# A change to a kernel

A Trainium2 kernel in raw Bass. Each change is traced through the code before it is run; then its result is given, and at the end why.

## The inputs

From the reference program:

~~~python
kernel_name = 'mk_gnn_resnorm_d4_gnn_r16_f038f3'
~~~

The reference program's inputs, by name, type and shape:

~~~text
x: float32 [6250, 32]
src: int32 [200000]
dst: int32 [200000]
edge_attr_32: float32 [200000, 32]
edge_weight: float32 [200000]
L1_gnn_lin0_w: float32 [32, 32]
L1_gnn_lin0_b: float32 [32]
L1_gnn_en1_w: float32 [128, 32]
L1_gnn_en1_b: float32 [128]
L1_gnn_en2_w: float32 [1024, 128]
L1_gnn_en2_b: float32 [1024]
L1_gnn_conv_bias: float32 [32]
L1_gnn_gru_wih: float32 [96, 32]
L1_gnn_gru_whh: float32 [96, 32]
L1_gnn_gru_bih: float32 [96]
L1_gnn_gru_bhh: float32 [96]
L2_gnn_weight: float32 [32, 32]
L2_gnn_bias: float32 [32]
~~~

## The kernel

This version passes the check below. Parts that the changes do not touch are left out, as marked.

~~~python
from contextlib import ExitStack, contextmanager
import concourse.bass as bass
from concourse import mybir
from concourse.alu_op_type import AluOpType as ALU
F32 = mybir.dt.float32
BF16 = mybir.dt.bfloat16
F16 = mybir.dt.float16
I32 = mybir.dt.int32
U32 = mybir.dt.uint32
ACT = mybir.ActivationFunctionType
AX = mybir.AxisListType.X
P = 128
NODES, D, EDGES, K = 6250, 32, 200000, 128
EQ, ET = 125, 1600
NQ, NM = 98, 64
WN = 8
NC = NM // WN
NB, PW = 4, 16
HI, LO = 49, 16
NW = HI * LO
# ... lines 21 to 28 stand in the diff
GATE = 4 * D
META = 5
ROW = META + D
STEPS0, STEPS1, ALPHA, EPS = 3, 6, 0.9, 1e-5
ST, SBODIES = 16, 50
HT, HBODIES = 40, 20
RT = ET // 16
# ... lines 36 to 39 left out
def phase(nc, *names):
    with ExitStack() as ctx:
        sems = [ctx.enter_context(nc.semaphore(n)) for n in names]
        with nc.Block() as block:
            yield (block, *sems)
        nc.gpsimd.dma_reset()
        for s in sems:
            nc.gpsimd.sem_clear(s)
        nc.all_engine_barrier()
class Chain:
    def __init__(self, eng, sem, base=0):
        self.eng, self.sem, self.base, self.n = eng, sem, base, 0
    def __call__(self, ins):
# ... lines 53 to 64 stand in the diff
def hold(eng, sem):
    eng.sem_inc(sem, 1)
class Mem:
    pass
def load_nodes(sp, dst, dram, sem):
    sp.dma_start(dst[0:FULL, :], dram[0:FULL * NM, :].rearrange("(q m) f -> q (m f)", m=NM)).then_inc(sem, 16)
    sp.dma_start(dst[FULL:FULL + 1, 0:REST * D],
                 dram[FULL * NM:NODES, :].rearrange("(q m) f -> q (m f)", q=1)).then_inc(sem, 16)
# ... lines 73 to 75 left out
        def _(sp):
            sp.dma_start(m.src[:, :], src.rearrange("(q t) -> q t", t=ET)).then_inc(edges_in, 16)
            sp.dma_start(m.dst[:, :], dst.rearrange("(q t) -> q t", t=ET)).then_inc(edges_in, 16)
            sp.dma_start(m.wcol[:, :], weight.rearrange("(q t) -> q t", t=ET)).then_inc(edges_in, 16)
            sp.wait_ge(edges_in, 48)
        @block.gpsimd
        def _(pool):
            nc.gpsimd.iota(m.iota_i[:, :], [[1, NW]], base=0, channel_multiplier=0).then_inc(iotas, 1)
            nc.gpsimd.iota(m.pcol_i[:, :], [[1, 1]], base=0, channel_multiplier=1).then_inc(iotas, 1)
# ... lines 85 to 119 left out
def count_windows(nc, m):
    with phase(nc, "hots", "counted", "stored", "filled", "turned", "copied") as (
# ... lines 122 to 136 left out
        def _(pe):
            for k in range(8):
# ... lines 139 to 141 left out
                for j in range(4):
                    c = (k % 4) * 4 + j
                    mm = nc.tensor.transpose(m.ps_g[0:RT, k % 4, j * EQ:(j + 1) * EQ], digit[:, c * RT:(c + 1) * RT],
                                             m.ident[0:EQ, 0:EQ])
                mm.then_inc(turned, 1)
            for g in range(2):
                half = slice(g * P, (g + 1) * P)
                mm = nc.tensor.matmul(m.ps_count[:, half], m.zero_b[0:1, 0:HI], m.zero_b[0:1, 0:P],
                                      start=True, stop=False, skip_group_check=True)
            mm.then_inc(counted, 2)
            with pe.Fori(0, HBODIES) as i:
                for h in range(2):
                    pe.wait_ge(hots, i * 4 + h * 2 + 2)
                    for t in range(HT):
                        g = (h * HT + t) % ST
                        mm = nc.tensor.matmul(m.ps_count[:, g * LO:(g + 1) * LO], m.hot_hi[h][:, t, :],
                                              m.hot_lo[h][:, t, :], start=False, stop=False, skip_group_check=True)
                    mm.then_inc(counted, 1)
            for g in range(2):
                half = slice(g * P, (g + 1) * P)
                mm = nc.tensor.matmul(m.ps_count[:, half], m.zero_b[0:1, 0:HI], m.zero_b[0:1, 0:P],
# ... lines 163 to 165 left out
        def _(act):
            for k in range(8):
                act.wait_ge(turned, k + 1)
                nc.scalar.activation(m.rows_t[:, k, :], m.ps_g[0:RT, k % 4, 0:4 * EQ], ACT.Copy).then_inc(copied, 1)
# ... lines 170 to 184 left out
def place_windows(nc, m):
    with phase(nc, "placed", "scanned", "split_up", "numbered", "kept") as (
            block, placed, scanned, split_up, numbered, kept):
        @block.vector
        def _(dve):
# ... lines 190 to 200 left out
            dve.sem_inc(scanned, 1)
# ... lines 202 to 208 left out
            do(V.tensor_scalar_add(m.first[:, :], m.first[:, :], float(PAD)))
            for c in range(OC):
                do(V.tensor_scalar_add(m.tnum[:, :], m.pcol[:, :], float(OQ * c)))
                do(V.tensor_scalar(b[0:OQ, :], m.first[0:OQ, :], m.tnum[0:OQ, 0:1], None, ALU.is_le))
                do(V.tensor_reduce(m.begun[:, :], b[0:OQ, :], AX, ALU.add))
                do(V.tensor_tensor(m.row_of[:, c:c + 1], m.tnum[0:OQ, :], m.begun[:, :], ALU.subtract))
# ... lines 215 to 220 stand in the diff
                do(V.tensor_tensor(m.starts[:, g * LO:(g + 1) * LO], m.starts[:, (g - 1) * LO:g * LO],
                                   m.count[:, (g - 1) * LO:g * LO], ALU.add))
        @block.sync
        def _(sp):
            sp.wait_ge(scanned, 1)
            sp.dma_start(m.row_dram.unsqueeze(0), m.first_slot[0:1, :]).then_inc(split_up, 16)
# ... lines 227 to 237 stand in the diff
               "scat_a", "scat_b", "win_a", "win_b", "own", "win_ready", "held_sp", "held_pool") as (
            block, row_meta, hots, compared, based, added, taken, started, used, attr_a, attr_b, scat_a, scat_b,
            win_a, win_b, own, win_ready, held_sp, held_pool):
        attr_in, scattered, win_in = (attr_a, attr_b), (scat_a, scat_b), (win_a, win_b)
        @block.sync
        def _(sp):
            for i in peeled(sp, SBODIES):
                for h in range(2):
                    half = i * 2 + h
                    sp.wait_ge(compared, half * ST + ST)
                    hold(sp, held_sp)
                    sp.wait_ge(hots, half * 5 + 5)
                    hold(sp, held_sp)
                    part = bass.ds(half * ST * EQ, ST * EQ)
                    sp.dma_start(m.win_row[h], m.win_rows[part].unsqueeze(0).broadcast_to([EQ, ST * EQ])).then_inc(
                        win_in[h], 16)
                    sp.dma_start(m.whi_row[h], m.whi_rows[part].unsqueeze(0).broadcast_to([HI, ST * EQ])).then_inc(
# ... lines 255 to 257 left out
                    sp.dma_start(m.rows[h][:, :, META:ROW],
                                 attr_v[:, bass.ds(i * 2 * ST + h * ST, ST), :]).then_inc(attr_in[h], 16)
# ... lines 260 to 273 left out
        def _(dve):
# ... lines 275 to 297 left out
            def place(i, half, h):
# ... lines 299 to 329 left out
        def _(pe):
            mm = nc.tensor.matmul
# ... lines 332 to 335 left out
            with pe.Fori(0, SBODIES) as i:
                for h in range(2):
                    half = i * 2 + h
# ... lines 339 to 358 left out
        def _(act):
            with act.Fori(0, SBODIES) as i:
                for h in range(2):
                    act.wait_ge(added, i * 2 + h + 1)
                    nc.scalar.activation(m.start_sb[h], m.ps_start, ACT.Copy).then_inc(started, 1)
def unpack_rows(nc, m):
    slots_v = m.slots.rearrange("(s t) r -> s (t r)", t=TP)
    with phase(nc, "rows_a", "rows_b", "rows_c", "rows_d", "meta_kept", "masked", "degs", "deg_sb",
               "deg_out_a", "deg_out_b", "deg_out_c", "deg_out_d", "held_sp") as (block, *sems):
        rows_in, (meta_kept, masked, degs, deg_sb), deg_out, held_sp = sems[0:4], sems[4:8], sems[8:12], sems[12]
        @block.sync
        def _(sp):
            with sp.Fori(0, BODIES) as i:
                for h in range(L):
                    n = i * L + h
                    sp.wait_ge(meta_kept, n * 2 + 2)
                    hold(sp, held_sp)
                    sp.wait_ge(degs, n + 1)
                    hold(sp, held_sp)
                    sp.dma_start(m.rowin[h], slots_v[:, bass.ds(n * TC * ROW, TC * ROW)]).then_inc(rows_in[h], 16)
        @block.vector
        def _(dve):
            V = nc.vector
            dve.sem_inc(meta_kept, 2 * L)
            with dve.Fori(0, BODIES) as i:
                for h in range(L):
                    n = i * L + h
                    dve.wait_ge(rows_in[h], i * 16 + 16)
                    rows = m.rowin[h].rearrange("s (t r) -> s t r", r=ROW)
# ... lines 388 to 392 left out
                    V.tensor_tensor(m.mask[h], rows[:, :, 1].unsqueeze(2).broadcast_to([P, TC, WN]),
                                    m.node1[:, :].unsqueeze(1).broadcast_to([P, TC, WN]),
                                    ALU.is_equal).then_inc(masked, 1)
        @block.tensor
        def _(pe):
            pe.sem_inc(degs, L)
            with pe.Fori(0, BODIES) as i:
                for h in range(L):
                    n = i * L + h
                    rows = m.rowin[h].rearrange("s (t r) -> s t r", r=ROW)
                    pe.wait_ge(rows_in[h], i * 16 + 16)
                    pe.wait_ge(masked, n + 1)
# ... lines 405 to 410 left out
        def _(act):
            act.sem_inc(deg_sb, 2)
            for i in peeled(act, BODIES):
                for h in range(L):
# ... lines 415 to 417 left out
                    nc.scalar.activation(m.deg_s[h], m.ps_deg[h % 2], ACT.Copy).then_inc(deg_sb, 1)
                    act.wait_ge(deg_sb, n + 3)
                    act.dma_start(m.deg_dram[:, bass.ds(n * TC * WN, TC * WN)], m.deg_s[h]).then_inc(deg_out[h], 16)
# ... lines 421 to 428 stand in the diff
        @block.vector
        def _(dve):
            V = nc.vector
# ... lines 432 to 437 stand in the diff
                V.tensor_scalar(m.into[ch % 2], m.rows_f[0:OQ, :], m.row_of[:, ch:ch + 1], None,
                                ALU.is_equal).then_inc(placed, 1)
            dve.wait_ge(summed, OC)
            for b in range(4):
                V.tensor_copy(m.src_c[:, b * (JT // 4):(b + 1) * (JT // 4)],
                              m.ps_g[:, b, 0:JT // 4]).then_inc(moved, 1)
            dve.wait_ge(moved, 4)
        @block.tensor
        def _(pe):
            def turn_chunk(ch):
                if ch >= 2:
# ... lines 449 to 454 stand in the diff
                    turn_chunk(ch + 1)
                pe.wait_ge(turned_sb, ch + 1)
                pe.wait_ge(placed, ch + 1)
                for b in range(4):
                    mm = nc.tensor.matmul(m.ps_g[:, b, 0:JT // 4], m.src_turned[ch % 2],
                                          m.into[ch % 2][:, b * (JT // 4):(b + 1) * (JT // 4)],
                                          start=(ch == 0), stop=(ch == OC - 1))
                mm.then_inc(summed, 1)
        @block.scalar
        def _(act):
            for ch in range(OC):
                act.wait_ge(turned, ch + 1)
                if ch >= 2:
                    act.wait_ge(summed, ch - 1)
                nc.scalar.activation(m.src_turned[ch % 2], m.ps_s2[ch % 2][0:OQ, 0:P], ACT.Copy).then_inc(turned_sb, 1)
def owner_of(own, c):
    return own.rearrange("t (q c) -> t c q", c=NC)[:, c, :]
def own_tiles(nc, m, dve, own, named, used):
    for ch in range(OC):
        if ch >= 2:
            dve.wait_ge(used, ch - 1)
        nc.vector.tensor_scalar(own[ch % 2], m.iota[0:OQ, :], m.win_of[:, ch:ch + 1], None, ALU.is_equal).then_inc(named, 1)
def node_degrees(nc, m):
    with phase(nc, "deg_in", "named", "summed", "copied", "rooted", "own") as (
            block, deg_in, named, summed, copied, rooted, own):
        @block.sync
        def _(sp):
            for j in range(3):
                sp.dma_start(m.deg_t[:, :, j * WN:(j + 1) * WN],
                             m.deg_dram[j, :].rearrange("(ch t n) -> t ch n", t=OQ, n=WN)).then_inc(deg_in, 16)
        @block.tensor
        def _(pe):
            pe.wait_ge(deg_in, 48)
            for ch in range(OC):
                pe.wait_ge(named, ch + 1)
                for c in range(NC):
                    mm = nc.tensor.matmul(m.ps_degree[:, c * 3 * WN:(c + 1) * 3 * WN], owner_of(m.own_e[ch % 2], c),
                                          m.deg_t[:, ch, :], start=(ch == 0 and c == 0), stop=(ch == OC - 1),
                                          skip_group_check=True)
                mm.then_inc(summed, 1)
        @block.vector
        def _(dve):
# ... lines 497 to 499 left out
            dve.wait_ge(summed, OC)
# ... lines 501 to 508 left out
            dve.sem_inc(copied, 1)
# ... lines 510 to 514 left out
        def _(act):
            act.wait_ge(copied, 1)
            nc.scalar.activation(m.deg_w, m.deg_w, ACT.Sqrt, scale=2.0 ** 30).then_inc(rooted, 1)
            for x in (m.inv_self, m.inv_in, m.inv_out):
                nc.scalar.activation(x, x, ACT.Sqrt).then_inc(rooted, 1)
def rows_of_batch(nc, m, i, h, q):
    first = h * TC + q * TS
    table = bass.at_runtime_partition(m.row_at[0:1, first:first + TS], i)
    _, rows = nc.values_load_multi_w_load_instructions(
# ... lines 524 to 541 stand in the diff
                            f(i, i * L + h - lag, h - lag)
                        elif not is_first(i):
                            f(i - 1, i * L + h - lag, h - lag + L)
            if tail is not None:
                tail()
            for late in range(max(lag for _, lag in steps)):
                for f, lag in steps:
                    if lag > late:
                        h = L + late - lag
# ... lines 551 to 623 stand in the diff
            pe.sem_inc(summed, L)
            pe.sem_inc(folded, L)
# ... lines 626 to 632 stand in the diff
                    s = mm(m.ps_s[:, a, :, :], m.xs[h][:, a * P:(a + 1) * P], m.mask[h][:, 4 * a:4 * a + 4, :],
                           start=True, stop=True)
                s.then_inc(summed, 1)
            def group(matmuls, pair):
                for x in matmuls:
                    d, j = x // 4, x % 4
                    last = mm(m.ps_pj[D * j:D * (j + 1), :], m.en2[:, x, :], m.g[pair][:, x, :, :],
                              start=(d == 0), stop=(d == D // 4 - 1))
                return last
            def outer(i, n, h):
                pe.wait_ge(eh_in[h % 2], i * 32 + h // 2 * 16 + 16)
                for u in range(U):
                    if u % (U // 2) == 0:
                        pe.wait_ge(made, 2 * n + u // (U // 2) + 1 + 2 * L)
                    pe.wait_ge(g_sb, n * U + u + 1)
# ... lines 648 to 651 left out
                    o.then_inc(g_done, 1)
                    if is_first(i) and h < 2:
                        continue
                    if u == U // 2 - 1:
                        if h % 2 == 0:
                            pe.wait_ge(g_sb, n * U + 4)
                            pe.wait_ge(pj_sb, n + 2)
                        first = (h % 2) * D // 2
                        last = group(range(first, first + D // 2), 1 - h // 2)
                        if h % 2 == 1:
                            last.then_inc(grouped, 2)
            def last_group():
                pe.wait_ge(g_sb, BODIES * L * U + 4)
                pe.wait_ge(pj_sb, BODIES * L + 2)
                group(range(D), 1).then_inc(grouped, 2)
            def fold(i, n, h):
                pe.wait_ge(s_sb, n * 4 + 5)
                pe.wait_ge(pj_sb, n - h % 2 + 6)
                pe.wait_ge(out_sb, n + 1)
                mm(m.ps_out, m.pj[h // 2][:, (h % 2) * P:(h % 2 + 1) * P], m.fold, start=True, stop=False)
                mm(m.ps_out, m.s[h], after, start=False, stop=True).then_inc(folded, 1)
            skewed(pe, (fold, 4), (sum_rows, 0), (outer, 0), tail=last_group)
        @block.scalar
        def _(act):
            copy = ACT.Copy
            act.sem_inc(s_sb, 1)
            act.sem_inc(out_sb, 1)
            act.sem_inc(g_sb, 4)
            act.sem_inc(pj_sb, 4)
            def copy_sums(i, n, h):
                act.wait_ge(summed, n + 1 + L)
                act.wait_ge(folded, n + 1)
                for j in range(4):
# ... lines 685 to 696 stand in the diff
                act.wait_ge(grouped, n + 5)
                act.wait_ge(folded, n - 3 + L)
                nc.scalar.activation(m.pj[h // 2], m.ps_pj, copy).then_inc(pj_sb, 2)
            def store(i, n, h):
                act.wait_ge(folded, n + 1 + L)
                wait_after_first(act, stored[h], i * 16)
# ... lines 703 to 709 stand in the diff
    GT, GJ = 16 * TC, 16 * JC
    per = 2 if weight is not None else 1
    with phase(nc, "idx_a", "idx_b", "idx_c", "idx_d", "got_a", "got_b", "got_c", "got_d", "put_a", "put_b", "put_c",
               "put_d", "in_a", "in_b", "in_c", "in_d", "st_a", "st_b", "st_c", "st_d", "masked", "summed", "s_sb",
               "folded", "out_sb", "landed", "held_sp", "held_pool", "attr_a", "attr_b", "eh_a", "eh_b", "unpacked", "turned",
               "turned_sb", "encoded", "biased", "relu") as (block, *sems):
        idx_in, got, put, loaded, stored = (sems[4 * k:4 * k + 4] for k in range(5))
        masked, summed, s_sb, folded, out_sb, landed, held_sp, held_pool = sems[20:28]
        attr_in, eh_out, (unpacked, turned, turned_sb, encoded, biased, relu) = sems[28:30], sems[30:32], sems[32:38]
        slots_v = m.slots.rearrange("(s t) r -> s (t r)", t=TP)
        def skewed(eng, *steps, bodies=BODIES):
# ... lines 721 to 733 left out
        def _(pool):
            for i in peeled(pool, JBODIES):
                for h in range(L):
                    pool.wait_ge(idx_in[h], i * 16 + 16)
                    wait_after_first(pool, put[h], i * 16)
# ... lines 739 to 746 left out
        def _(act):
            def prefetch(i, n, h):
                wait_after_first(act, got[h], i * GJ)
                act.dma_start(m.idx[h], m.src_c[:, bass.ds(n * JC, JC)]).then_inc(idx_in[h], 16)
            def keep(i, n, h):
                act.wait_ge(got[h], i * GJ + GJ)
                act.dma_start(m.xg_dram[:, bass.ds(n * JC * D, JC * D)], m.xg[h]).then_inc(put[h], 16)
                act.wait_ge(put[h], i * 16 + 16)
                act.sem_inc(landed, 1)
            skewed(act, (prefetch, 0), (keep, 2), bodies=JBODIES)
        @block.sync
        def _(sp):
            def fetch(i, n, h):
                for q in range(2):
                    rows = rows_of_batch(nc, m, i, h, q)
# ... lines 762 to 769 left out
            def store(i, n, h):
# ... lines 771 to 792 left out
        def _(dve):
# ... lines 794 to 796 left out
            def meta(n, word):
                return m.meta_t[:, bass.ds(n * TC * 3, TC * 3)].rearrange("s (t r) -> s t r", r=3)[:, :, word]
# ... lines 799 to 806 left out
            def copy_sums(i, n, h):
                dve.wait_ge(summed, n + 1 + L)
                dve.wait_ge(folded, n + 1)
                for j in range(4):
                    rows = slice(D * j, D * (j + 1))
# ... lines 812 to 846 left out
        def _(pe):
            mm = nc.tensor.matmul
# ... lines 849 to 880 left out
def add_tiles(nc, m):
    with phase(nc, "parts_a", "parts_b", "parts_c", "parts_d", "named", "agg") as (block, *sems):
# ... lines 883 to 885 left out
        def _(sp):
            parts = m.part_dram.rearrange("(ch t n) o -> t ch (n o)", t=OQ, n=WN)
            for j in range(4):
                a, b = bounds[j], bounds[j + 1]
                sp.dma_start(m.parts[:, a:b, :], parts[:, a:b, :]).then_inc(parts_in[j], 16)
        @block.vector
        def _(dve):
            own_tiles(nc, m, dve, m.own_p, named, agg)
        @block.tensor
        def _(pe):
            for ch in range(OC):
                if ch in bounds:
                    pe.wait_ge(parts_in[bounds.index(ch)], 16)
                pe.wait_ge(named, ch + 1)
                for c in range(NC):
                    mm = nc.tensor.matmul(m.agg_of[c], owner_of(m.own_p[ch % 2], c), m.parts[:, ch, :],
                                          start=(ch == 0 and c % 2 == 0), stop=(ch == OC - 1),
                                          skip_group_check=True)
                mm.then_inc(agg, 1)
            pe.wait_ge(agg, OC)
def by_node(x, rows=NM):
    return x.unsqueeze(2).broadcast_to([NQ, rows, D])
def by_feature(x, rows=NM):
# ... lines 909 to 912 left out
    V = nc.vector
# ... lines 914 to 934 left out
        def _(dve):
            do = Chain(dve, cleared)
            for t in (m.x, m.en1, m.lin0, m.gru_i, m.gru_h):
                do(nc.vector.memset(t, 0.0))
# ... lines 939 to 946 left out
            def spread(x, rows, times):
                return x.unsqueeze(0).unsqueeze(0).broadcast_to([rows, times, x.shape[0]])
# ... lines 949 to 969 left out
        def _(dve):
            do = Chain(dve, own)
            V = nc.vector
            do(V.tensor_tensor(m.gate_b[:, 0:2 * D], m.bias_i[:, 0:2 * D], m.bias_h[:, 0:2 * D], ALU.add))
            do(V.tensor_copy(m.gate_b[:, 2 * D:3 * D], m.bias_i[:, 2 * D:3 * D]))
            do(V.tensor_copy(m.gate_b[:, 3 * D:GATE], m.bias_h[:, 2 * D:3 * D]))
# ... lines 976 to 979 left out
            def _(dve):
                do = Chain(dve, own)
                do(nc.vector.tensor_tensor(feats(m.y), feats(src), by_node(m.inv_w), ALU.mult))
                dve.sem_inc(ready, 1)
            @block.sync
            def _(sp):
                store_nodes(sp, m, m.y, ready, stored)
# ... lines 987 to 1004 left out
            def _(sp):
                store_nodes(sp, m, m.y, ready, stored)
# ... lines 1007 to 1015 left out
        def _(dve):
            layer_norm(nc, m, Chain(dve, own), to_act, from_act, m.x, m.h)
        @block.scalar
        def _(act):
            root_for_norm(nc, m, act, to_act, from_act)
def turn(nc, m, pe, x, out_i, turned, turned_sb):
    for c in range(NB):
# ... lines 1023 to 1025 left out
        for j in range(4):
            mm = nc.tensor.transpose(m.ps_s2[s % 2][:, j * NQ:(j + 1) * NQ], x[:, (4 * c + j) * P:(4 * c + j + 1) * P],
# ... lines 1028 to 1035 left out
def first_state(nc, m):
    with phase(nc, "turned", "turned_sb", "out_ps", "biased", "ready", "stored") as (
            block, turned, turned_sb, out_ps, biased, ready, stored):
        @block.tensor
        def _(pe):
            turn(nc, m, pe, m.x, 0, turned, turned_sb)
            pe.wait_ge(turned_sb, NB)
            for c in range(NB):
                for j in range(4):
                    mm = nc.tensor.matmul(m.agg[c][:, j * P:(j + 1) * P], m.turned_m[:, 4 * c + j, :], m.lin0,
                                          start=True, stop=True)
            mm.then_inc(out_ps, 1)
        @block.scalar
        def _(act):
            copy_turned(nc, m, act, m.turned_m, 0, turned, turned_sb)
            act.wait_ge(biased, NB)
            nc.scalar.activation(m.h, m.h, ACT.Relu).then_inc(ready, 1)
        @block.vector
        def _(dve):
            dve.wait_ge(out_ps, 1)
            for c in range(NB):
                nc.vector.tensor_tensor(feats(m.h[:, c * PW * D:(c + 1) * PW * D]), feats(m.agg[c]),
                                        by_feature(m.lin0_b, PW), ALU.add).then_inc(biased, 1)
        @block.sync
        def _(sp):
            store_nodes(sp, m, m.h, ready, stored)
# ... lines 1062 to 1112 left out
        def _(sp):
            store_nodes(sp, m, m.h, ready, stored)
# ... lines 1115 to 1124 left out
        def _(dve):
            Chain(dve, own)(nc.vector.tensor_tensor(feats(m.y), feats(m.x), by_node(by), ALU.mult))
            dve.sem_inc(ready, 1)
        @block.sync
        def _(sp):
            store_nodes(sp, m, m.y, ready, stored)
# ... lines 1131 to 1136 left out
        def _(dve):
            V = nc.vector
            do = Chain(dve, own)
            for c in range(NB):
                do(V.tensor_tensor(feats(m.h[:, c * PW * D:(c + 1) * PW * D]), feats(m.agg[c]),
                                   by_node(m.inv_in[:, c * PW:(c + 1) * PW], PW), ALU.mult))
            do(V.tensor_tensor(feats(m.h), feats(m.h), by_feature(m.b2), ALU.add))
            do(V.tensor_scalar_max(m.h, m.h, 0.0))
# ... lines 1145 to 1151 left out
        def _(dve):
            V = nc.vector
            do = Chain(dve, own)
            for c in range(NB):
                part = slice(c * PW * D, (c + 1) * PW * D)
                do(V.tensor_tensor(m.h[:, part], m.agg[c], m.y[:, part], ALU.add))
            do(V.tensor_tensor(feats(m.h), feats(m.h), by_node(m.inv_self), ALU.mult))
    norm_phase(nc, m)
def store_result(nc, m, out):
    with phase(nc, "stored") as (block, stored):
        @block.sync
        def _(sp):
            sp.dma_start(out[0:FULL * NM, :].rearrange("(q m) f -> q (m f)", m=NM),
                         m.x[0:FULL, :]).then_inc(stored, 16)
            sp.dma_start(out[FULL * NM:NODES, :].rearrange("(q m) f -> q (m f)", q=1),
                         m.x[FULL:FULL + 1, 0:REST * D]).then_inc(stored, 16)
            sp.wait_ge(stored, 32)
def build(nc, x, src, dst, attr, weight, w, out):
    m = Mem()
    with ExitStack() as whole:
        def make(stack):
            def sb(name, shape, dt=F32, halves=0):
                if halves:
                    return [stack.enter_context(nc.sbuf_tensor(f"sb_{name}{i}", shape, dt))[:] for i in range(halves)]
                return stack.enter_context(nc.sbuf_tensor(f"sb_{name}", shape, dt))[:]
            return sb
        sb = make(whole)
        dram = lambda name, shape, dt=F32: nc.dram_tensor(name, shape, dt, kind="Internal").ap()
        m.slots = dram("slots", [P * TP, ROW])
        m.eh_dram = dram("eh", [P, TP * K])
        m.node_dram = dram("node_rows", [NQ * NM, D])
        m.part_dram = dram("parts", [TP * WN, D])
# ... lines 1184 to 1190 stand in the diff
        m.ps_g = banks4
        m.agg = [banks4[0:NQ, c, :] for c in range(NB)]
        m.agg_of = [banks4[0:NQ, c // 2, (c % 2) * WN * D:(c % 2 + 1) * WN * D] for c in range(NC)]
        m.ps_pair = [banks4[:, b, :].rearrange("k (t i n) -> k t i n", t=2, n=WN) for b in range(4)]
        m.ps_s = banks_s[:, 0, 0:TC * WN].rearrange("p (a j n) -> p a j n", j=4, n=WN)
# ... lines 1196 to 1198 left out
        m.mask_ps = [banks_p[:, 1, h * TC * WN:(h + 1) * TC * WN].rearrange("p (t n) -> p t n", n=WN) for h in range(L)]
        m.ps_p2 = [banks_p[0:NQ, h, :] for h in range(2)]
        m.ps_count = banks_s[0:HI, 0, 0:ST * LO]
        m.ps_src = banks_s[0:NQ, 1, 0:NM]
        m.ps_base = [banks4[0:EQ, b, 0:ST * LO] for b in range(2)]
        m.ps_start = banks4[0:HI, 2, 0:ST * LO]
# ... lines 1205 to 1213 stand in the diff
        m.deg_w, m.positive, m.inv_w, m.inv_self, m.inv_in, m.inv_out, m.stat = (
            sb(n, [NQ, NM]) for n in ("deg_w", "positive", "inv_w", "inv_self", "inv_in", "inv_out", "stat"))
        with ExitStack() as setup:
            sb = make(setup)
            m.win, m.whi, m.wlo, m.shi, m.slo = (sb(n, [EQ, ET]) for n in ("win", "whi", "wlo", "shi", "slo"))
            m.meta = sb("meta", [EQ, ET * META])
            m.pcol = sb("pcol", [P, 1])
            m.before = sb("before", [P, P])
            m.zero_b = sb("zero_b", [1, P], BF16)
            m.count, m.starts, m.total = sb("count", [HI, ST * LO]), sb("starts", [HI, ST * LO]), sb("total", [HI, LO])
            m.zeros = sb("zeros", [P, OQ * ROW])
            with ExitStack() as stage:
                sb = make(stage)
                m.src, m.dst, m.tmp_i, m.key_i = (sb(n, [EQ, ET], I32) for n in ("src", "dst", "tmp_i", "key_i"))
                m.wcol = sb("wcol", [EQ, ET])
                m.iota_i, m.pcol_i = sb("iota_i", [P, NW], I32), sb("pcol_i", [P, 1], I32)
                prepare_edges(nc, m, src, dst, weight)
            with ExitStack() as stage:
                sb = make(stage)
# ... lines 1233 to 1239 stand in the diff
                count_windows(nc, m)
                place_windows(nc, m)
            with ExitStack() as stage:
                sb = make(stage)
                m.start_sb = sb("start_sb", [HI, ST * LO], halves=2)
# ... lines 1245 to 1248 left out
                m.ahead, m.win_now = sb("ahead", [EQ, ST], halves=2), sb("win_now", [EQ, ST], halves=2)
# ... lines 1250 to 1252 left out
                m.rows = sb("rows", [EQ, ST, ROW], halves=2)
# ... lines 1254 to 1259 left out
        sb = make(whole)
        m.src_c, m.meta_t = sb("src_c", [P, JT], U32), sb("meta_t", [P, TP * 3])
        m.mask = sb("mask", [P, TC, WN], halves=L)
        eh = sb("eh_sb", [P, 2, TC * K])
        m.eh = [eh[:, h] for h in range(2)]
# ... lines 1265 to 1269 left out
        m.gru_i, m.gru_h = sb("gru_i", [P, 4 * GATE]), sb("gru_h", [P, 4 * GATE])
        m.bias_i, m.bias_h, m.gate_b = (sb(n, [NQ, k]) for n, k in (("bias_i", 96), ("bias_h", 96), ("gate_b", GATE)))
        load_everything(nc, m, x, w)
        with ExitStack() as encode:
# ... lines 1274 to 1279 stand in the diff
            m.deg_t = sb("deg_t", [OQ, OC, 3 * WN])
            m.own_e = sb("own_e", [OQ, NW], halves=2)
            unpack_rows(nc, m)
            close_up_sources(nc, m)
# ... lines 1284 to 1291 stand in the diff
        m.parts = g[0:OQ, 0].rearrange("p i t n -> p (i t n)")[:, 0:OC * WN * D].rearrange("p (ch x) -> p ch x", ch=OC)
        m.gates = g[0:NQ, 1].rearrange("p i t n -> p (i t n)")
        m.s_diag = sb("s", [P, TC // 4, 4, WN], halves=L)
        m.s = [x.rearrange("p a j n -> p (a j n)") for x in m.s_diag]
        m.part = sb("part", [P, D], halves=L)
        m.pj = sb("pj", [P, 2 * P], halves=2)
        spread = spread.rearrange("p h t i n -> p (h t i n)")
# ... lines 1299 to 1305 left out
            def _(dve):
                do = Chain(dve, own)
                for x in m.s:
                    do(nc.vector.memset(x, 0.0))
# ... lines 1310 to 1314 left out
def kernel(x, src, dst, edge_attr_32, edge_weight, L1_gnn_lin0_w, L1_gnn_lin0_b, L1_gnn_en1_w, L1_gnn_en1_b,
# ... lines 1316 to 1322 left out
    def put(name, a):
        arrays[name] = np.ascontiguousarray(a)
        return nc.dram_tensor(name, arrays[name].shape, mybir.dt.from_np(arrays[name].dtype), kind="ExternalInput").ap()
# ... lines 1326 to 1339 left out
~~~

## The check

Each version is built for the chip and then run in the instruction-level simulator with its race detector on. The run must end, and the outputs must be finite and agree with the reference within bounds. A version can fail by a data race, a semaphore race, a deadlock, NaN or inf, wrong values, a read of memory that it has not written, or a refusal by the build. The simulator fills memory that was never written with NaN and refuses most reads of bytes that still belong to an earlier tile.

## Change 1, to the kernel above

~~~diff
--- before.py
+++ after.py
@@ -21,8 +21,10 @@
 TC, L, BODIES = 16, 4, 38
 TP = L * TC * BODIES
 TS = TC // 2
-JC, JBODIES, JL = 8, 49, 32
+JC, JBODIES = 8, 49
 JT = L * JC * JBODIES
+RING = 64
+AT = TS + 1
 EC, BATCHES = 8, L * BODIES
 OQ, OC = 128, 19
 PAD = TP - (EDGES - 1) // P - NW
@@ -53,12 +55,15 @@
         self.n += 1
         ins.then_inc(self.sem, 1)
         self.eng.wait_ge(self.sem, self.base + self.n)
-def peeled(eng, count, ahead=1):
+def peeled(eng, count, ahead=1, behind=0):
     yield from range(ahead)
-    with eng.Fori(ahead, count) as i:
+    with eng.Fori(ahead, count - behind) as i:
         yield i
+    yield from range(count - behind, count)
 def is_first(i):
     return isinstance(i, int) and i == 0
+def is_last(i, count):
+    return isinstance(i, int) and i == count - 1
 def wait_after_first(eng, sem, value):
     if not is_first(value):
         eng.wait_ge(sem, value)
@@ -215,6 +220,8 @@
                 do(V.tensor_scalar(m.win_of[:, c:c + 1], m.begun[:, :], -1.0, float(NW), ALU.mult, ALU.add))
             do(V.tensor_scalar(m.row_of[:, :], m.row_of[:, :], float(1 - PAD), 0.0, ALU.add, ALU.max))
             do(V.tensor_copy(m.row_of_i[:, :], m.row_of[:, :]))
+            do(V.tensor_scalar(m.ring_of_i[:, :], m.row_of_i[:, :], RING - 1, 5, ALU.bitwise_and, ALU.logical_shift_left))
+            do(V.tensor_scalar(m.block_of_i[:, :], m.row_of_i[:, :], 3, 0xff, ALU.logical_shift_right, ALU.bitwise_and))
             dve.sem_inc(numbered, 1)
             dve.wait_ge(split_up, 32)
             for g in range(1, ST):
@@ -227,11 +234,16 @@
             sp.wait_ge(split_up, 16)
             sp.dma_start(m.starts[:, 0:LO], m.row_dram.rearrange("(h l) -> h l", l=LO)).then_inc(split_up, 16)
             sp.wait_ge(numbered, 1)
-            sp.dma_start(m.row_of_dram.rearrange("(ch t) -> t ch", t=OQ), m.row_of_i[:, :],
+            for kept_in, numbers in ((m.row_of_dram, m.row_of_i), (m.ring_of_dram, m.ring_of_i), (m.block_of_dram, m.block_of_i)):
+                sp.dma_start(kept_in.rearrange("(ch t) -> t ch", t=OQ), numbers[:, :],
+                             allow_slow_non_contiguous=True).then_inc(kept, 16)
+            sp.wait_ge(kept, 48)
+            sp.dma_start(m.row_at[:, :], m.row_of_dram.rearrange("(i k) -> i k", k=L * TC)).then_inc(kept, 16)
+            halves = m.ring_at.rearrange("i (g a) -> i g a", a=AT)
+            sp.dma_start(halves[:, :, 0:TS], m.ring_of_dram.rearrange("(i g e) -> i g e", g=2 * L, e=TS)).then_inc(kept, 16)
+            sp.dma_start(halves[:, :, TS:AT], m.block_of_dram.rearrange("(i g e) -> i g e", g=2 * L, e=TS)[:, :, TS - 1:TS],
                          allow_slow_non_contiguous=True).then_inc(kept, 16)
-            sp.wait_ge(kept, 16)
-            sp.dma_start(m.row_at[:, :], m.row_of_dram.rearrange("(i k) -> i k", k=L * TC)).then_inc(kept, 16)
-            sp.wait_ge(kept, 32)
+            sp.wait_ge(kept, 96)
 def scatter_rows(nc, m, attr):
     attr_v = attr.rearrange("(q t) f -> q t f", t=ET)
     with phase(nc, "row_meta", "hots", "compared", "based", "added", "taken", "started", "used", "attr_a", "attr_b",
@@ -421,8 +433,16 @@
             for h in range(L):
                 act.wait_ge(deg_out[h], BODIES * 16)
 def close_up_sources(nc, m):
-    with phase(nc, "numbers", "counted", "turned", "turned_sb", "placed", "summed", "moved") as (
-            block, numbers, counted, turned, turned_sb, placed, summed, moved):
+    with phase(nc, "numbers", "counted", "turned", "turned_sb", "placed", "summed", "moved", "reached", "totalled",
+               "rounded", "kept") as (
+            block, numbers, counted, turned, turned_sb, placed, summed, moved, reached, totalled, rounded, kept):
+        @block.sync
+        def _(sp):
+            sp.wait_ge(rounded, 3)
+            sp.dma_start(m.need_dram.unsqueeze(0), m.need_i[:, :]).then_inc(kept, 16)
+            sp.wait_ge(kept, 16)
+            sp.dma_start(m.need_at[:, :], m.need_dram.rearrange("(i k) -> i k", k=L)).then_inc(kept, 16)
+            sp.wait_ge(kept, 32)
         @block.gpsimd
         def _(pool):
             nc.gpsimd.iota(m.rows_i[:, :], [[1, JT]], base=0, channel_multiplier=0).then_inc(numbers, 1)
@@ -432,6 +452,15 @@
             dve.wait_ge(numbers, 1)
             V.tensor_copy(m.rows_f[:, :], m.rows_i[:, :]).then_inc(counted, 1)
             dve.wait_ge(counted, 1)
+            ends = m.rows_f.rearrange("p (b e) -> p b e", e=JC)[0:OQ, :, JC - 1]
+            V.memset(m.ones[:, :], 1.0).then_inc(reached, 1)
+            for ch in range(OC):
+                V.tensor_scalar(m.reached[:, ch, :], ends, m.row_of[:, ch:ch + 1], None, ALU.is_ge).then_inc(reached, 1)
+            dve.wait_ge(totalled, 1)
+            do = Chain(dve, rounded)
+            do(V.tensor_scalar_add(m.need_f[:, :], m.ps_need, -1.0))
+            do(V.tensor_copy(m.need_i[:, :], m.need_f[:, :]))
+            do(V.tensor_scalar(m.need_i[:, :], m.need_i[:, :], 3, 0xffff, ALU.logical_shift_right, ALU.bitwise_and))
             for ch in range(OC):
                 if ch >= 2:
                     dve.wait_ge(summed, ch - 1)
@@ -449,6 +478,10 @@
                     pe.wait_ge(turned_sb, ch - 1)
                 nc.tensor.transpose(m.ps_s2[ch % 2][0:OQ, 0:P], m.src_t[:, ch * OQ:(ch + 1) * OQ],
                                     m.ident[:, :]).then_inc(turned, 1)
+            pe.wait_ge(reached, OC + 1)
+            for ch in range(OC):
+                mm = nc.tensor.matmul(m.ps_need, m.ones[:, :], m.reached[:, ch, :], start=(ch == 0), stop=(ch == OC - 1))
+            mm.then_inc(totalled, 1)
             turn_chunk(0)
             for ch in range(OC):
                 if ch + 1 < OC:
@@ -524,18 +557,49 @@
         table, engines=[mybir.EngineType.SP], min_val=0, max_val=JT - 1,
         skip_runtime_bounds_check_because="place_windows keeps every number between 0 and JT - 1")
     return rows
+def ring_rows(nc, m, engine, i, h, q):
+    first = (2 * h + q) * AT
+    table = bass.at_runtime_partition(m.ring_at[0:1, first:first + AT], i)
+    _, places = nc.values_load_multi_w_load_instructions(
+        table, engines=[engine], min_val=0, max_val=(RING - 1) * D,
+        skip_runtime_bounds_check_because="place_windows keeps every place within the ring and every block below JT // JC")
+    return places
+def gather_rows(nc, m, pool, got, landed, room, held):
+    for b in range(JT // JC):
+        if b >= RING // JC:
+            pool.wait_ge(room, b - RING // JC + 1)
+            hold(pool, held)
+        elif b >= L:
+            pool.wait_ge(landed, b - L + 1)
+            hold(pool, held)
+        for t in range(JC):
+            row = b * JC + t
+            nc.gpsimd.indirect_dma_start(
+                m.xg_ring[:, row % RING * D:(row % RING + 1) * D], None, m.node_dram,
+                bass.IndirectOffsetOnAxis(ap=m.src_c[:, row:row + 1], axis=0)).then_inc(got[b % L], 16)
+def count_blocks(nc, m, sp, got, landed, copied, room):
+    for i in peeled(sp, JBODIES):
+        if not is_first(i):
+            table = bass.at_runtime_partition(m.need_at[0:1, 0:L], i - 1)
+            _, need = nc.values_load_multi_w_load_instructions(
+                table, engines=[mybir.EngineType.SP], min_val=0, max_val=2 * L * BODIES - 1,
+                skip_runtime_bounds_check_because="close_up_sources keeps every number between 0 and that of the last half batch")
+        for j in range(L):
+            sp.wait_ge(got[j], i * 16 * JC + 16 * JC)
+            sp.sem_inc(landed, 1)
+            if not is_first(i):
+                sp.wait_ge(copied, (need[j] & 511) + 1)
+                sp.sem_inc(room, 1)
 def conv_pass(nc, m, after):
-    GT, U = 16 * TC, TC // 2
-    sizes = [JL] * 47 + [16, 16, 16, 8, 8]
-    starts = [sum(sizes[:b]) for b in range(len(sizes))]
-    lane = lambda counts, b: 16 * sum(counts[b % 2:b + 1:2])
-    with phase(nc, "got_a", "got_b", "put_a", "put_b", "in_a", "in_b", "in_c", "in_d", "eh_a", "eh_b",
-               "st_a", "st_b", "st_c", "st_d", "landed", "masked", "twinned", "made", "summed", "g_done", "g_sb",
-               "s_sb", "grouped", "pj_sb", "folded", "out_sb", "held_sp") as (block, *sems):
-        got, put, loaded, eh_in, stored = sems[0:2], sems[2:4], sems[4:8], sems[8:10], sems[10:14]
-        (landed, masked, twinned, made, summed, g_done, g_sb, s_sb, grouped, pj_sb, folded, out_sb, held_sp) = sems[14:27]
-        def skewed(eng, *steps, tail=None):
-            for i in peeled(eng, BODIES, ahead=2):
+    U = TC // 2
+    with phase(nc, "got_a", "got_b", "got_c", "got_d", "eh_a", "eh_b", "st_a", "st_b", "st_c", "st_d", "landed", "room",
+               "copied", "masked", "twinned", "made", "summed", "g_done", "g_sb", "s_sb", "grouped", "pj_sb", "folded",
+               "out_sb", "held_dve", "held_pool") as (block, *sems):
+        got, eh_in, stored = sems[0:4], sems[4:6], sems[6:10]
+        (landed, room, copied, masked, twinned, made, summed, g_done, g_sb, s_sb, grouped, pj_sb, folded, out_sb,
+         held_dve, held_pool) = sems[10:26]
+        def skewed(eng, *steps, tail=None, behind=0):
+            for i in peeled(eng, BODIES, ahead=2, behind=behind):
                 for h in range(L):
                     for f, lag in steps:
                         if h >= lag:
@@ -551,73 +615,46 @@
                         f(BODIES - 1, (BODIES - 1) * L + h, h)
         @block.gpsimd
         def _(pool):
-            def keep(b):
-                pool.wait_ge(got[b % 2], lane(sizes, b))
-                row = starts[b]
-                pool.dma_start(m.xg_dram[:, row * D:(row + sizes[b]) * D], m.xg_two[b % 2][:, 0:sizes[b] * D]).then_inc(
-                    put[b % 2], 16)
-            def count(b):
-                pool.wait_ge(put[b % 2], b // 2 * 16 + 16)
-                pool.sem_inc(landed, sizes[b] // 8)
-            for b in range(len(sizes)):
-                for t in range(sizes[b]):
-                    row = starts[b] + t
-                    nc.gpsimd.indirect_dma_start(
-                        m.xg_two[b % 2][:, t * D:(t + 1) * D], None, m.node_dram,
-                        bass.IndirectOffsetOnAxis(ap=m.src_c[:, row:row + 1], axis=0)).then_inc(got[b % 2], 16)
-                    if b > 0 and t == 2:
-                        keep(b - 1)
-                    if b > 0 and t == 6:
-                        count(b - 1)
-            keep(len(sizes) - 1)
-            count(len(sizes) - 1)
-        @block.sync
-        def _(sp):
-            def fetch(i, n, h):
-                for q in range(2):
-                    rows = rows_of_batch(nc, m, i, h, q)
-                    if q == 0:
-                        sp.wait_ge(summed, n + 1)
-                        sp.wait_ge(made, 2 * n + 2)
-                        hold(sp, held_sp)
-                    sp.wait_ge(landed, ((rows[TS - 1] >> 3) & 255) + 1)
-                    hold(sp, held_sp)
-                    for t in range(TS):
-                        sp.dma_start(m.xs[h][:, (q * TS + t) * D:(q * TS + t + 1) * D],
-                                     m.xg_dram[:, bass.ds(rows[t] * D, D)]).then_inc(loaded[h], 16)
-            def fetch_eh(i, n, h):
-                sp.wait_ge(g_done, (n - 1 + L) * U)
-                hold(sp, held_sp)
-                sp.dma_start(m.eh[h % 2], m.eh_dram[:, bass.ds(n * TC * K, TC * K)]).then_inc(eh_in[h % 2], 16)
-            skewed(sp, (fetch, 0), (fetch_eh, 1))
+            gather_rows(nc, m, pool, got, landed, room, held_pool)
+        @block.sync
+        def _(sp):
+            count_blocks(nc, m, sp, got, landed, copied, room)
         @block.vector
         def _(dve):
             V = nc.vector
             dve.sem_inc(made, 2 * L)
             def meta(n, word):
                 return m.meta_t[:, bass.ds(n * TC * 3, TC * 3)].rearrange("s (t r) -> s t r", r=3)[:, :, word]
-            with dve.Fori(0, BODIES) as i:
-                for h in range(L):
-                    n = i * L + h
-                    dve.wait_ge(summed, n + 1)
-                    dve.wait_ge(made, 2 * n + 2)
-                    V.tensor_tensor(m.mask[h], meta(n, 0).unsqueeze(2).broadcast_to([P, TC, WN]),
-                                    m.node1[:, :].unsqueeze(1).broadcast_to([P, TC, WN]),
-                                    ALU.is_equal).then_inc(masked, 1)
-                    V.tensor_tensor(m.mask_ps[h], meta(n, 0).unsqueeze(2).broadcast_to([P, TC, WN]),
-                                    m.node1[:, :].unsqueeze(1).broadcast_to([P, TC, WN]),
-                                    ALU.is_equal).then_inc(twinned, 1)
+            def prepare(i, n, h):
+                dve.wait_ge(summed, n + 1)
+                dve.wait_ge(made, 2 * n + 2)
+                V.tensor_tensor(m.mask[h], meta(n, 0).unsqueeze(2).broadcast_to([P, TC, WN]),
+                                m.node1[:, :].unsqueeze(1).broadcast_to([P, TC, WN]),
+                                ALU.is_equal).then_inc(masked, 1)
+                V.tensor_tensor(m.mask_ps[h], meta(n, 0).unsqueeze(2).broadcast_to([P, TC, WN]),
+                                m.node1[:, :].unsqueeze(1).broadcast_to([P, TC, WN]),
+                                ALU.is_equal).then_inc(twinned, 1)
+                for q in range(2):
+                    places = ring_rows(nc, m, mybir.EngineType.DVE, i, h, q)
+                    dve.wait_ge(landed, (places[TS] & 255) + 1)
+                    hold(dve, held_dve)
+                    for t in range(TS):
+                        c = V.tensor_copy(m.xs[h][:, (q * TS + t) * D:(q * TS + t + 1) * D], m.xg_ring[:, bass.ds(places[t], D)])
+                    c.then_inc(copied, 1)
+            def spread_half(q):
+                def spread(i, n, h):
+                    tiles = slice(q * TS, (q + 1) * TS)
                     dve.wait_ge(twinned, n + 1)
-                    dve.wait_ge(loaded[h], i * GT + GT)
-                    for q in range(2):
-                        tiles = slice(q * TS, (q + 1) * TS)
-                        dve.wait_ge(g_done, (n - 1 + L) * U + (q + 1) * U // 2)
-                        V.tensor_tensor(
-                            m.spread[q],
-                            m.xs[h].rearrange("s (t i) -> s t i", i=D)[:, tiles, :].unsqueeze(3)
-                            .broadcast_to([P, TS, D, WN]),
-                            m.mask_ps[h][:, tiles, :].unsqueeze(2).broadcast_to([P, TS, D, WN]),
-                            ALU.mult).then_inc(made, 1)
+                    dve.wait_ge(copied, 2 * n + q + 1)
+                    dve.wait_ge(g_done, (n - 1 + L) * U + (q + 1) * U // 2)
+                    V.tensor_tensor(
+                        m.spread[q],
+                        m.xs[h].rearrange("s (t i) -> s t i", i=D)[:, tiles, :].unsqueeze(3)
+                        .broadcast_to([P, TS, D, WN]),
+                        m.mask_ps[h][:, tiles, :].unsqueeze(2).broadcast_to([P, TS, D, WN]),
+                        ALU.mult).then_inc(made, 1)
+                return spread
+            skewed(dve, (spread_half(0), 1), (prepare, 0), (spread_half(1), 1))
         @block.tensor
         def _(pe):
             mm = nc.tensor.matmul
@@ -626,7 +663,7 @@
             pe.sem_inc(grouped, 4)
             pe.sem_inc(g_done, L * U)
             def sum_rows(i, n, h):
-                pe.wait_ge(loaded[h], i * GT + GT)
+                pe.wait_ge(copied, 2 * n + 2)
                 pe.wait_ge(masked, n + 1)
                 pe.wait_ge(s_sb, n * 4 + 1)
                 for a in range(TC // 4):
@@ -685,12 +722,17 @@
                     rows = slice(D * j, D * (j + 1))
                     nc.scalar.activation(m.s_diag[h][rows, :, j, :],
                                          m.ps_s[rows, :, j, :], copy).then_inc(s_sb, 1)
+            def fetch_eh(n, h):
+                act.dma_start(m.eh[h % 2], m.eh_dram[:, bass.ds(n * TC * K, TC * K)]).then_inc(eh_in[h % 2], 16)
             def copy_outer(i, n, h):
                 for u in range(U):
                     act.wait_ge(g_done, (n + L) * U + u + 1)
                     t = (h % 2) * TC + 2 * u
                     nc.scalar.activation(m.g[h // 2][:, :, t:t + 2, :],
                                          m.ps_pair[u % 4].rearrange("k t i n -> k i t n"), copy).then_inc(g_sb, 1)
+                if not (is_last(i, BODIES) and h >= L - 2):
+                    act.wait_ge(g_done, (n + L) * U + U)
+                    fetch_eh(n + 2, h)
             def copy_groups(i, n, h):
                 if h % 2 == 0:
                     return
@@ -703,7 +745,9 @@
                 nc.scalar.activation(m.part[h], m.ps_out, copy).then_inc(out_sb, 1)
                 act.wait_ge(out_sb, n + 2)
                 act.dma_start(m.part_dram[bass.ds(n * TC * WN, TC * WN), :], m.part[h]).then_inc(stored[h], 16)
-            skewed(act, (store, 4), (copy_sums, 0), (copy_outer, 0), (copy_groups, 2))
+            for h in range(2):
+                fetch_eh(h, h)
+            skewed(act, (store, 4), (copy_sums, 0), (copy_outer, 0), (copy_groups, 2), behind=1)
             for h in range(L):
                 act.wait_ge(stored[h], BODIES * 16)
 def plain_pass(nc, m, weight, after, encode=None):
@@ -1184,7 +1228,9 @@
         m.deg_dram = dram("degree_parts", [3, TP * WN])
         m.row_dram = dram("window_counts", [NW])
         m.win_rows, m.whi_rows = dram("window_rows", [ET * EQ], F16), dram("window_digits", [ET * EQ], F16)
-        m.row_of_dram = dram("row_numbers", [TP], I32)
+        m.row_of_dram, m.ring_of_dram, m.block_of_dram = (
+            dram(n, [TP], I32) for n in ("row_numbers", "ring_places", "row_blocks"))
+        m.need_dram = dram("tiles_needed", [JT // JC], I32)
         m.xg_dram = dram("gathered_rows", [P, JT * D])
         psum = lambda name, n: whole.enter_context(nc.psum_tensor(name, [P, n, 512], F32))[:]
         banks4, banks_s, banks_p = psum("banks4", 4), psum("banks_s", 2), psum("banks_p", 2)
@@ -1205,9 +1251,11 @@
         m.ps_turn = banks_p[:, 0, 0:EC * D]
         m.ps_deg = [banks4[0:3, b, 0:TC * WN] for b in range(2)]
         m.ps_eh = [banks4[:, 2 * b:2 * b + 2, :] for b in range(2)]
+        m.ps_need = banks_p[0:1, 0, 0:JT // JC]
         m.ps_degree = banks4[0:NQ, 1, 0:NC * 3 * WN]
         m.iota, m.win_of = sb("iota", [P, NW]), sb("win_of", [OQ, OC])
         m.row_of, m.row_at = sb("row_of", [OQ, OC]), sb("row_at", [BODIES, L * TC], I32)
+        m.ring_at, m.need_at = sb("ring_at", [BODIES, 2 * L * AT], I32), sb("need_at", [JBODIES, L], I32)
         m.ident = sb("ident", [P, P])
         m.node1, m.fold = sb("node1", [P, WN]), sb("fold", [P, D])
         m.deg_out = sb("deg_out", [NQ, NM])
@@ -1233,7 +1281,8 @@
                 m.cnt, m.tiles, m.scan0, m.scan1, m.first, m.first_slot = (
                     sb(n, [P, NW]) for n in ("cnt", "tiles", "scan0", "scan1", "first", "first_slot"))
                 m.cnt_i = sb("cnt_i", [P, NW], I32)
-                m.tnum, m.begun, m.row_of_i = sb("tnum", [P, 1]), sb("begun", [OQ, 1]), sb("row_of_i", [OQ, OC], I32)
+                m.tnum, m.begun = sb("tnum", [P, 1]), sb("begun", [OQ, 1])
+                m.row_of_i, m.ring_of_i, m.block_of_i = (sb(n, [OQ, OC], I32) for n in ("row_of_i", "ring_of_i", "block_of_i"))
                 m.hot_hi = sb("hot_hi", [EQ, HT, HI], BF16, halves=2)
                 m.hot_lo = sb("hot_lo", [EQ, HT, LO], BF16, halves=2)
                 m.rows_t = sb("rows_t", [RT, 8, 4 * EQ], F16)
@@ -1274,6 +1323,8 @@
             sb = make(encode)
             m.src_t = sb("src_t", [P, TP])
             m.rows_i, m.rows_f = sb("rows_i", [P, JT], I32), sb("rows_f", [P, JT])
+            m.ones, m.reached = sb("ones", [OQ, 1]), sb("reached", [OQ, OC, JT // JC])
+            m.need_f, m.need_i = sb("need_f", [1, JT // JC]), sb("need_i", [1, JT // JC], I32)
             m.into, m.src_turned = sb("into", [OQ, JT], halves=2), sb("src_turned", [OQ, P], halves=2)
             m.rowin = sb("rowin", [P, TC * ROW], halves=L)
             m.deg_s = sb("deg_s", [3, TC * WN], halves=L)
@@ -1284,8 +1335,9 @@
             node_degrees(nc, m)
         sb = make(whole)
         m.idx = sb("idx", [P, JC], U32, halves=L)
-        xg = sb("xg", [P, 2 * JL * D])
-        m.xg, m.xg_two = ([xg[:, h * n:(h + 1) * n] for h in range(k)] for k, n in ((L, JC * D), (2, JL * D)))
+        xg = sb("xg", [P, RING * D])
+        m.xg_ring = xg
+        m.xg = [xg[:, h * JC * D:(h + 1) * JC * D] for h in range(L)]
         m.xs = sb("xs", [P, TC * D], halves=L)
         spread, g = sb("spread", [P, 2, TS, D, WN]), sb("g", [P, 2, D, 2 * TC, WN])
         m.spread, m.g = [spread[:, h] for h in range(2)], [g[:, h] for h in range(2)]
~~~

### Trace

1. The diff in order.
- Constants: `JL` goes; `RING = 64` and `AT = TS + 1 = 9` come.
- `peeled` gains `behind`; `is_last` is new.
- `place_windows` computes `ring_of_i` and `block_of_i`, and `kept` runs to 96.
- `close_up_sources` gains a sync block, `reached`, `totalled`, `rounded`, `kept`, and the matmuls into `ps_need`.
- New helpers are `ring_rows`, `gather_rows`, `count_blocks`.
- `conv_pass`: Pool gathers into `xg_ring`, DVE copies to `xs`, SP counts, ACT loads `eh`.
- Allocations: `ring_at`, `need_at`, `ring_of_i`, `block_of_i`, three DRAM tables, `ps_need`, `reached`, `ones`, `need_f`, `need_i`, and `xg` written with `RING`, its size unchanged.

2. Tables. JT = 4·8·49 = 1568, TP = 2432 = 128·19, TS = 8. `ring_of_i = (row & 63) << 5` is at most 2016; `block_of_i = row >> 3` is at most 195. Both ops of each `tensor_scalar` are bit operations on int32, which the Trainium skill's page on DVE scalar operands and raw-bit mode calls exact. `ring_of_dram` splits as 38·8·8 = 2432. `ring_at` is [38, 72], viewed [38, 8, 9]; places fill columns 0..7 and the block of tile 7 fills column 8, so all 9 are written. `sp.wait_ge(kept, 48)` covers all three stores before any table is read, and three more loads make 96. Closed.

3. Is the block of the last tile the highest of its half batch? `row_of = max(tnum - begun + 1 - PAD, 0)`, with PAD = 2432 − 1562 − 784 = 86. The tile counts are in unprinted lines, but the size of PAD fits at least one tile per window, so `begun` rises by 0 or 1 per tile and the row by 1 or 0. At tile 86 the row is 0; at tile 2431, 2431 − 784 + 1 − 86 = 1562. Rows never fall, and a half batch spans at most 8 consecutive rows, hence at most two blocks.

4. The need table. `ends` is row 8b+7. `reached` is 1 where `ends >= row_of`, so the 19 matmuls with `ones` count tiles with row ≤ 8b+7, at most 2432, exact in fp32. Shapes: [128,1] and [128,196] to [1,196], inside one bank. Less one, then `>> 3`, gives the last half batch that can read block b, at most 303, which is the stated `max_val`. Tile 0 has row 0, so the count is never 0. `reached` gets 1 + 19 = 20 = `OC + 1`. `do` makes three increments, matching `wait_ge(rounded, 3)`. `need_dram` is 196 = 49·4. `rows_f` is waited through `counted`.

5. Does `ps_need` meet another tensor? It is `banks_p[0:1, 0]`. DVE reads it after `totalled`, and PE goes on to `ps_s2` and `ps_g`. `ps_g` is `banks4`. The line of `ps_s2` is left out; the separately printed `ps_p2` is the one on `banks_p`. No printed line shows an overlap with a tensor that `close_up_sources` uses. DVE waits `totalled` before `into`, and PE raises it before needing `placed`: no cycle.

6. Space. Encode adds `reached` 19·196·4 = 14896 bytes and about 1.6 KB more. Printed encode tensors were about 55 KB, now about 72 KB. The later stage on the same base holds `g` 65536, `spread` 16384, `xg` 8192, `xs` 8192 and others, about 103 KB. The peak is therefore not in encode. `xg` is 64·32·4 = 8192 bytes, as 2·32·32·4 was. The permanent growth is 304 bytes of tables.

7. Ring, Pool and SP. Block b writes slot b mod 8. For b ≥ 8 Pool waits `room >= b-7`. SP at block number B = 4i+j raises `landed` to B+1, then for i ≥ 1 waits `copied >= need(B-4)+1` and raises `room` to B−3. So `room = b-7` arrives at B = b−4, after block b−8 is released, and b−8 owned the slot. Middle trip b = 100: room 93, B = 96, block 92 released. Last trip b = 195: room 188, B = 191, block 187 released. Lifetime closes at `sp.wait_ge(copied, (need[j] & 511) + 1)`.

8. Can one `got[j]` be met by increments of two blocks? Block b+4 is issued only after `landed` for b: through `landed >= b-3` for blocks 4..7, through `room` after. SP waits i·128 + 128, all eight DMAs of 16. The full count is awaited, which the Trainium skill's DMA page requires. Final value 49·128 = 6272.

9. Does the ring deadlock? At B, `landed` is already B+1 when SP waits for the last half batch of block B−4. That half batch can reach only block B−3. Earlier ones need less. For B = 4, half batch `need(0)` may need block 1; landed is 5. At B = 195 SP waits on block 191, and its half batch may need 192, landed at 193. No wait circles.

10. DVE `prepare`. Is `xs[h]` free? `summed >= n+1` with seed 4 means batches through n−4 are summed; `made >= 2n+2` with seed 8 means both spreads of n−4 are done. `landed` is waited at block+1. Copies read `ds(places[t], 32)`, ending by 2048. Only the eighth copy raises `copied`. The Trainium skill states VectorE is strict FIFO, with the next operation held until the pipe empties, so the last completion covers the seven before. Readers wait: spread on `2n+q+1`, PE on `2n+2`. A read of stale `xs` by the same engine is closed by that wait.

11. DVE order at trip n: spread 0 of n−1, prepare n, spread 1 of n−1. PE's `outer(n-1)` second half thus waits behind `prepare(n)`. That wants `summed` for n−4, spreads of n−4, and landed blocks, none depending on `outer(n-1)`. `g_done` for spread q of batch n is 8(n−1)+4(q+1) less the seed: the matching half of batch n−1 is consumed. The tail has lag 1: h = 3, spreads 0 and 1 of batch 151. `made` keeps its order and ends at 8+304.

12. `eh` moved to ACT. `fetch_eh(h, h)` loads batches 0 and 1; after batch n, `g_done >= (n+4)·8+8` says PE is done with `eh[h % 2]`, and n+2 has the same parity. The loops run 0, 1, Fori(2, 37), 37, so `is_last` sees an int at 37 and skips h = 2, 3; the last load is 151. The count for n is i·32 + (h//2)·16 + 16, and the lane's previous load was already consumed. Each step runs exactly 38 times per h. Store's lag of 4 uses i−1, which is 0 only at the static trip.

13. Operands and builder. `xg_ring` is SBUF on Pool DMA and DVE; `values_load` now runs for DVE with nine values, against eight on SP before. The builder's register limit is not printed; SP already carried 64 loads per loop body, DVE has 72. The gathers outstanding are at most 32. The semaphores are 26, against 27. `plain_pass` keeps `row_at`, `xg_dram` and four `xg` slices of 256.

14. Weighing. The riskiest access is the DVE copy from a ring slot that Pool refills; it closes on `room`, fed by `copied` and `need_at`. What stays open is builder behaviour with register loads on DVE and the unprinted bank of `ps_s2`. Neither shows a fault in printed lines, so the forecast is that the version passes.

Verdict before the run: it passes the check (chance of passing: 77 in 100).

### Result

The version passed the check. It also gave the right result on a Trainium2 chip.

## Why change 1 passed

A near version failed with a semaphore race:

~~~text
SemaphoreRace: Pool (I-12463) increments semaphore 160:got_a from 128 to 144 and is not ordered after SP (I-17448)'s wait for it >= 128, which can be met by Pool (I-12367) (incremented it to 16), Pool (I-12370) (incremented it to 32), Pool (I-12373) (incremented it to 48), Pool (I-12376) (incremented it to 64), Pool (I-12379) (incremented it to 80), Pool (I-12382) (incremented it to 96), Pool (I-12385) (incremented it to 112), Pool (I-12388) (incremented it to 128) and also by Pool (I-12370) (incremented it to 32), Pool (I-12373) (incremented it to 48), Pool (I-12376) (incremented it to 64), Pool (I-12379) (incremented it to 80), Pool (I-12382) (incremented it to 96), Pool (I-12385) (increme [cut]
~~~

From that version to this one (the hunks that bear on the fault; 3 others are left out):

~~~diff
--- before.py
+++ after.py
@@ -565,8 +565,11 @@
         skip_runtime_bounds_check_because="place_windows keeps every place within the ring and every block below JT // JC")
     return places
-def gather_rows(nc, m, pool, got, room, held):
+def gather_rows(nc, m, pool, got, landed, room, held):
     for b in range(JT // JC):
         if b >= RING // JC:
             pool.wait_ge(room, b - RING // JC + 1)
+            hold(pool, held)
+        elif b >= L:
+            pool.wait_ge(landed, b - L + 1)
             hold(pool, held)
         for t in range(JC):
@@ -613,5 +616,5 @@
         @block.gpsimd
         def _(pool):
-            gather_rows(nc, m, pool, got, room, held_pool)
+            gather_rows(nc, m, pool, got, landed, room, held_pool)
         @block.sync
         def _(sp):
~~~

The easiest place to break is the reuse of `got[b % L]`: blocks 0 and 4 both raise `got_a`, by eight increments of 16 each. SP waits for 128 to learn that block 0 has landed.

In the near version `gather_rows` had no wait before block 8, so Pool could issue block 4 while block 0 was in flight. The message shows it: Pool's step "from 128 to 144" is not ordered after SP's wait for 128, and a second set of increments that starts at the one to 32, without the one to 16, can also meet that wait.

The lines `elif b >= L:` and `pool.wait_ge(landed, b - L + 1)` prevent this. Block 4 needs `landed >= 1`, which SP raises only after its `got[0]` wait. From block 8 on, `pool.wait_ge(room, b - RING // JC + 1)` does the same: `room` reaches b-7 in SP's trip for block b-4, after that trip's wait on the same lane. The rule comes from the message. The Trainium skill's DMA page gives the same hazard: completions of a later DMA can fill the count of an earlier one.

The three hunks left out are not printed, so what they change cannot be read here; the message names only `got_a`.

The trace in hindsight. Step 8 decided it: it asked whether one `got[j]` wait can be met by two blocks and closed it with `landed` for blocks 4 to 7 and `room` after.

Step 10 is false in "with the next operation held until the pipe empties": the Trainium skill says an operation that is not held starts earlier, and that DRAIN is not a data-visibility fence. The eight copies with one increment rest on in-order completion, which both runs bore out here.

Step 3 (one tile per window), step 5 (the bank of `ps_s2`), step 6 (space) and step 13 (register limit) rested on left-out lines or a guess. The build and check settle steps 5, 6 and 13 for this kernel. The pass supports step 3 only for the tested inputs.

To carry over. When a change lets gathers run ahead over a rotating set of DMA semaphores, check for every block, the first ones before the ring's own wait included, that the next block's DMAs on a semaphore are issued only after the consumer's wait for the previous block's full count on it, or after the increments which that wait counts.
